# A change to a kernel

A Trainium2 kernel in raw Bass. Each change is traced through the code before it is run; then its result is given, and at the end why.

## The reference

~~~python
import numpy as np
import jax
import jax.numpy as jnp
def _softmax(x, axis=-1):
    return jax.nn.softmax(x, axis=axis)
def _gelu(x):
    return jax.nn.gelu(x, approximate=True)
def _silu(x):
    return jax.nn.silu(x)
def _sigmoid(x):
    return jax.nn.sigmoid(x)
def _layernorm(x, axis=-1, eps=1e-05):
    m = jnp.mean(x, axis=axis, keepdims=True)
    v = jnp.var(x, axis=axis, keepdims=True)
    return (x - m) / jnp.sqrt(v + eps)
def _scatter_add(tgt, idx, src, axis=0):
    return tgt.at[idx].add(src)
def _segment_sum(src, seg, n):
    return jax.ops.segment_sum(src, seg, n)
kernel_name = 'mk_cond_resid_d1_seqx_r2_f87d8e'
def setup_inputs(seed: int=0):
    np.random.seed(seed)
    _w = jnp.asarray
    def _rec_inputs():
        import jax
        import jax.numpy as jnp
        _rk = jax.random.key(seed)
        x = -7.109e-05 + 0.9999 * jax.random.normal(jax.random.fold_in(_rk, 1), (128, 128, 1024), jnp.float32)
        _lenS = 128 - jax.random.randint(jax.random.fold_in(_rk, 7), (128,), 0, max(1, 128 // 4) + 1, jnp.int32)
        _lenS2 = 128 - jax.random.randint(jax.random.fold_in(_rk, 8), (128,), 0, max(1, 128 // 4) + 1, jnp.int32)
        itok_B_0_7 = jax.random.randint(jax.random.fold_in(_rk, 11), (128,), 0, 8, jnp.int32)
        return (x, itok_B_0_7)
    x, itok_B_0_7 = _rec_inputs()
    def _L0_cond_setup():
        import jax, jax.numpy as jnp
        import numpy as np
        B, C, D, T, N_SUBJECTS = (128, 128, 128, 1024, 8)
        key = jax.random.key(seed)
        kx, ks, kw = jax.random.split(key, 3)
        x = jax.random.normal(kx, (B, C, T), dtype=jnp.float32)
        subjects = jax.random.randint(ks, (B,), 0, N_SUBJECTS, dtype=jnp.int64)
        weights = jax.random.normal(kw, (N_SUBJECTS, C, D), dtype=jnp.float32) * (1.0 / C ** 0.5)
        return {'x': x, 'subjects': subjects, 'weights': weights}
    _L0_cond_all = _L0_cond_setup()
    _L0_cond_in = {k: v for k, v in _L0_cond_all.items() if k in ('weights',)}
    del _L0_cond_all
    return {'x': x, 'itok_B_0_7': itok_B_0_7, 'L0_cond_weights': _L0_cond_in['weights']}
def reference(x, itok_B_0_7, L0_cond_weights):
    import jax
    import jax.numpy as jnp
    def _L0_cond_ref(x, subjects, weights):
        import jax, jax.numpy as jnp
        import numpy as np
        B, C, D, T, N_SUBJECTS = (128, 128, 128, 1024, 8)
        w = weights[subjects]
        out = jnp.einsum('bct,bcd->bdt', x, w)
        return out
    x = x + _L0_cond_ref(x, itok_B_0_7, L0_cond_weights)
    return x
_drawn_inputs = setup_inputs
def setup_inputs(seed=0):
    import zlib
    import numpy as np
    out = dict(_drawn_inputs(seed))
    spreads = {}
    factors = {}
    for name, (base, spread) in spreads.items():
        noise = np.random.default_rng([zlib.crc32(name.encode()), seed]).standard_normal(out[name].shape)
        drawn = base * np.exp(spread * noise) if base else spread * noise
        out[name] = jnp.asarray(drawn.astype(out[name].dtype))
    for name, factor in factors.items():
        out[name] = (out[name] * factor).astype(out[name].dtype)
    return out
~~~

## The kernel

This version passes the check below.

~~~python
import numpy as np
import concourse.bass as bass
from concourse import mybir
from contextlib import ExitStack
PSUM_BANK_COLS = 512
DMA_INC = 16
SLOTS = 12
PICK_AHEAD = 4
PRODUCTS = 2
def subject_residual_kernel(nc, x, subjects, weights, out):
    f32, i32 = mybir.dt.float32, mybir.dt.int32
    B, C, T = x.shape
    S, _, D = weights.shape
    assert C == D == nc.NUM_PARTITIONS
    H, R = C // 2, 2
    TILES = B // 2
    LAPS, REST = divmod(TILES, SLOTS)
    assert LAPS and SLOTS % PRODUCTS == 0 and REST % PRODUCTS == 0 and REST == PICK_AHEAD
    BANKS = T // PSUM_BANK_COLS
    LOW, HIGH = slice(0, H), slice(H, C)
    add = mybir.AluOpType.add
    x_of_tile = x.rearrange("(n a) (h r) t -> n (a h) (r t)", a=2, r=R)
    out_of_tile = out.rearrange("(n a) (h r) t -> n (a h) (r t)", a=2, r=R)
    with ExitStack() as ctx:
        x_ring = ctx.enter_context(nc.sbuf_tensor("x_ring", [C, SLOTS, R, T], f32))
        weight_halves = ctx.enter_context(nc.sbuf_tensor("weight_halves", [C, S // 2, R, D], f32))
        weight_bank = ctx.enter_context(nc.sbuf_tensor("weight_bank", [C, S, R, D], f32))
        weight_ring = ctx.enter_context(nc.sbuf_tensor("weight_ring", [C, SLOTS, R, D], f32))
        crossed = ctx.enter_context(nc.sbuf_tensor("crossed", [C, 2, T], f32))
        subject_row = ctx.enter_context(nc.sbuf_tensor("subject_row", [1, B], i32))
        product = [[ctx.enter_context(nc.psum_tensor(f"product{i}_{a}", [D, T], f32)) for a in range(2)]
                   for i in range(PRODUCTS)]
        subjects_in = ctx.enter_context(nc.semaphore("subjects_in"))
        weights_in = ctx.enter_context(nc.semaphore("weights_in"))
        bank_low = ctx.enter_context(nc.semaphore("bank_low"))
        bank_high = ctx.enter_context(nc.semaphore("bank_high"))
        x_in = [ctx.enter_context(nc.semaphore(f"x_in{s}")) for s in range(SLOTS)]
        x_out = [ctx.enter_context(nc.semaphore(f"x_out{s}")) for s in range(SLOTS)]
        picked = ctx.enter_context(nc.semaphore("picked"))
        multiplied = ctx.enter_context(nc.semaphore("multiplied"))
        summed = ctx.enter_context(nc.semaphore("summed"))
        copied = ctx.enter_context(nc.semaphore("copied"))
        joined = ctx.enter_context(nc.semaphore("joined"))
        block = ctx.enter_context(nc.Block())
        @block.sync
        def _(sp):
            def load(tile, slot, stored):
                sp.wait_ge(x_out[slot], stored)
                sp.dma_start(x_ring[:, slot, :, :], x_of_tile[bass.ds(tile, 1)]).then_inc(x_in[slot], DMA_INC)
            sp.dma_start(weight_halves[:, :, :, :],
                         weights.rearrange("(i a) (h r) d -> (a h) i (r d)", a=2, r=R)).then_inc(weights_in, DMA_INC)
            for slot in range(SLOTS):
                sp.dma_start(x_ring[:, slot, :, :], x_of_tile[slot]).then_inc(x_in[slot], DMA_INC)
            with sp.Fori(1, LAPS) as lap:
                for slot in range(SLOTS):
                    load(lap * SLOTS + slot, slot, lap * DMA_INC)
            for slot in range(REST):
                load(LAPS * SLOTS + slot, slot, DMA_INC * LAPS)
        @block.vector
        def _(dve):
            def sums(tile, slot):
                low, high = product[slot % PRODUCTS]
                dve.wait_ge(multiplied, tile + 1)
                dve.tensor_tensor(x_ring[LOW, slot, 0, :], low[LOW, :], x_ring[LOW, slot, 0, :], add)
                dve.tensor_tensor(x_ring[HIGH, slot, 0, :], high[HIGH, :], x_ring[HIGH, slot, 0, :], add)
                dve.tensor_tensor(x_ring[LOW, slot, 1, :], low[HIGH, :], x_ring[LOW, slot, 1, :], add).then_inc(summed, 1)
            dve.sem_inc(summed, PRODUCTS)
            dve.wait_ge(weights_in, DMA_INC)
            for i in range(S // 2):
                for place, parity in ((0, 0), (1, 1)):
                    cols = slice(place * H, (place + 1) * H)
                    dve.tensor_copy(weight_bank[LOW, 2 * i, :, cols], weight_halves[LOW, i, :, parity::2])
                    last = dve.tensor_copy(weight_bank[LOW, 2 * i + 1, :, cols], weight_halves[HIGH, i, :, parity::2])
            last.then_inc(bank_low, 1)
            with dve.Fori(0, LAPS) as lap:
                for slot in range(SLOTS):
                    sums(lap * SLOTS + slot, slot)
            for slot in range(REST):
                sums(LAPS * SLOTS + slot, slot)
        @block.scalar
        def _(act):
            def cross(tile, slot):
                act.wait_ge(multiplied, tile + 1)
                act.copy(crossed[HIGH, slot % 2, :], product[slot % PRODUCTS][1][LOW, :]).then_inc(copied, 1)
            def store(tile, slot):
                act.wait_ge(summed, tile + (PRODUCTS + 1))
                act.wait_ge(joined, tile + 1)
                act.dma_start(out_of_tile[bass.ds(tile, 1)], x_ring[:, slot, :, :]).then_inc(x_out[slot], DMA_INC)
            def step(tile, slot):
                act.wait_ge(joined, tile - 1)
                cross(tile, slot)
                store(tile - 1, (slot - 1) % SLOTS)
            act.dma_start(subject_row[0:1, :], subjects.rearrange("(one b) -> one b", one=1)).then_inc(subjects_in, DMA_INC)
            act.sem_inc(copied, PRODUCTS)
            act.wait_ge(weights_in, DMA_INC)
            for i in range(S // 2):
                for place, parity in ((0, 1), (1, 0)):
                    cols = slice(place * H, (place + 1) * H)
                    act.copy(weight_bank[HIGH, 2 * i, :, cols], weight_halves[LOW, i, :, parity::2])
                    last = act.copy(weight_bank[HIGH, 2 * i + 1, :, cols], weight_halves[HIGH, i, :, parity::2])
            last.then_inc(bank_high, 1)
            cross(0, 0)
            cross(1, 1)
            store(0, 0)
            for slot in range(2, SLOTS):
                act.wait_ge(joined, slot - 1)
                cross(slot, slot)
                store(slot - 1, slot - 1)
            with act.Fori(1, LAPS) as lap:
                for slot in range(SLOTS):
                    step(lap * SLOTS + slot, slot)
            for slot in range(REST):
                step(LAPS * SLOTS + slot, slot)
            store(TILES - 1, REST - 1)
            for slot in range(SLOTS):
                act.wait_ge(x_out[slot], DMA_INC * (LAPS + (slot < REST)))
        @block.gpsimd
        def _(pool):
            def pick(tile, slot):
                for a, half in enumerate((LOW, HIGH)):
                    subject = pool.value_load(subject_row[0:1, bass.ds(tile * 2 + a, 1)], min_val=0, max_val=S - 1)
                    done = pool.tensor_copy(weight_ring[half, slot, :, :], weight_bank[half, bass.ds(subject, 1), :, :])
                done.then_inc(picked, 1)
            def join(tile, slot):
                pool.wait_ge(copied, tile + (PRODUCTS + 1))
                pool.tensor_tensor(x_ring[HIGH, slot, 1, :], crossed[HIGH, slot % 2, :], x_ring[HIGH, slot, 1, :],
                                   add).then_inc(joined, 1)
            pool.wait_ge(subjects_in, DMA_INC)
            pool.wait_ge(bank_low, 1)
            pool.wait_ge(bank_high, 1)
            for tile in range(PICK_AHEAD):
                pick(tile, tile)
            with pool.Fori(0, LAPS) as lap:
                for slot in range(SLOTS):
                    join(lap * SLOTS + slot, slot)
                    pick(lap * SLOTS + (slot + PICK_AHEAD), (slot + PICK_AHEAD) % SLOTS)
            for slot in range(REST):
                join(LAPS * SLOTS + slot, slot)
        @block.tensor
        def _(pe):
            def multiply(tile, slot, landed):
                pe.wait_ge(picked, tile + 1)
                pe.wait_ge(summed, tile + 1)
                pe.wait_ge(copied, tile + 1)
                pe.wait_ge(x_in[slot], landed)
                for n in range(BANKS):
                    cols = slice(n * PSUM_BANK_COLS, (n + 1) * PSUM_BANK_COLS)
                    for r in range(R):
                        for a, half in enumerate((LOW, HIGH)):
                            last = pe.matmul(product[slot % PRODUCTS][a][:, cols], weight_ring[half, slot, r, :],
                                             x_ring[half, slot, r, cols], start=r == 0, stop=r == R - 1,
                                             tile_position=(a * H, 0))
                last.then_inc(multiplied, 1)
            with pe.Fori(0, LAPS) as lap:
                for slot in range(SLOTS):
                    multiply(lap * SLOTS + slot, slot, lap * DMA_INC + DMA_INC)
            for slot in range(REST):
                multiply(LAPS * SLOTS + slot, slot, DMA_INC * (LAPS + 1))
def kernel(x, itok_B_0_7, L0_cond_weights):
    import concourse.bacc as bacc
    from concourse.bass_utils import run_bass_kernel_spmd
    nc = bacc.Bacc("TRN2", target_bir_lowering=False, num_devices=1)
    arrays = {"x": np.ascontiguousarray(x), "subjects": np.ascontiguousarray(itok_B_0_7),
              "weights": np.ascontiguousarray(L0_cond_weights)}
    given = [nc.dram_tensor(name, a.shape, mybir.dt.from_np(a.dtype), kind="ExternalInput").ap()
             for name, a in arrays.items()]
    out = nc.dram_tensor("out", arrays["x"].shape, mybir.dt.float32, kind="ExternalOutput").ap()
    subject_residual_kernel(nc, *given, out)
    return run_bass_kernel_spmd(nc, [arrays], core_ids=[0]).results[0]["out"]
~~~

## The check

Each version is built for the chip and then run in the instruction-level simulator with its race detector on. The run must end, and the outputs must be finite and agree with the reference within bounds. A version can fail by a data race, a semaphore race, a deadlock, NaN or inf, wrong values, a read of memory that it has not written, or a refusal by the build. The simulator fills memory that was never written with NaN and refuses most reads of bytes that still belong to an earlier tile. The race detector takes semaphore waits and drains, with what follows from them, as order. Queue order serves between TensorE's matmuls and transposes, except in the row-tile case below; on another engine it does not order a compute instruction's write after an earlier compute instruction's read, whatever the distance. It also counts as data races, when nothing orders them, two engines on one PSUM bank and 32-partition quadrant, reads included; two matmuls from different row tiles of one tiling mode into one bank and quadrant; and two Pool instructions in which different Q7 cores both read or both write the same 16 partitions, the cores being counted from each operand's start partition. A wait on an engine's compute instruction covers its earlier compute instructions. Most reads of SBUF or PSUM bytes last written under another tensor's name are refused, padding included.

## Change 1, to the kernel above

~~~diff
--- before.py
+++ after.py
@@ -15,9 +15,11 @@
     H, R = C // 2, 2
     TILES = B // 2
     LAPS, REST = divmod(TILES, SLOTS)
-    assert LAPS and SLOTS % PRODUCTS == 0 and REST % PRODUCTS == 0 and REST == PICK_AHEAD
+    assert LAPS and SLOTS % PRODUCTS == 0 and REST % PRODUCTS == 0 and REST == PICK_AHEAD > PRODUCTS
     BANKS = T // PSUM_BANK_COLS
     LOW, HIGH = slice(0, H), slice(H, C)
+    EVEN, ODD = slice(0, H), slice(H, D)
+    EVENS, ODDS = slice(0, S, 2), slice(1, S, 2)
     add = mybir.AluOpType.add
     x_of_tile = x.rearrange("(n a) (h r) t -> n (a h) (r t)", a=2, r=R)
     out_of_tile = out.rearrange("(n a) (h r) t -> n (a h) (r t)", a=2, r=R)
@@ -26,13 +28,17 @@
         weight_halves = ctx.enter_context(nc.sbuf_tensor("weight_halves", [C, S // 2, R, D], f32))
         weight_bank = ctx.enter_context(nc.sbuf_tensor("weight_bank", [C, S, R, D], f32))
         weight_ring = ctx.enter_context(nc.sbuf_tensor("weight_ring", [C, SLOTS, R, D], f32))
-        crossed = ctx.enter_context(nc.sbuf_tensor("crossed", [C, 2, T], f32))
+        eye = ctx.enter_context(nc.sbuf_tensor("eye", [C, H], f32))
         subject_row = ctx.enter_context(nc.sbuf_tensor("subject_row", [1, B], i32))
         product = [[ctx.enter_context(nc.psum_tensor(f"product{i}_{a}", [D, T], f32)) for a in range(2)]
                    for i in range(PRODUCTS)]
         subjects_in = ctx.enter_context(nc.semaphore("subjects_in"))
         weights_in = ctx.enter_context(nc.semaphore("weights_in"))
+        eye_zero = ctx.enter_context(nc.semaphore("eye_zero"))
+        eye_low = ctx.enter_context(nc.semaphore("eye_low"))
+        eye_high = ctx.enter_context(nc.semaphore("eye_high"))
         bank_low = ctx.enter_context(nc.semaphore("bank_low"))
+        eyes_added = ctx.enter_context(nc.semaphore("eyes_added"))
         bank_high = ctx.enter_context(nc.semaphore("bank_high"))
         x_in = [ctx.enter_context(nc.semaphore(f"x_in{s}")) for s in range(SLOTS)]
         x_out = [ctx.enter_context(nc.semaphore(f"x_out{s}")) for s in range(SLOTS)]
@@ -40,7 +46,6 @@
         multiplied = ctx.enter_context(nc.semaphore("multiplied"))
         summed = ctx.enter_context(nc.semaphore("summed"))
         copied = ctx.enter_context(nc.semaphore("copied"))
-        joined = ctx.enter_context(nc.semaphore("joined"))
         block = ctx.enter_context(nc.Block())
         @block.sync
         def _(sp):
@@ -56,90 +61,83 @@
                     load(lap * SLOTS + slot, slot, lap * DMA_INC)
             for slot in range(REST):
                 load(LAPS * SLOTS + slot, slot, DMA_INC * LAPS)
+        @block.gpsimd
+        def _(pool):
+            pool.memset(eye[:, :], 0.0).then_inc(eye_zero, 1)
+            pool.wait_ge(eye_zero, 1)
+            for begin, made in ((0, eye_low), (H, eye_high)):
+                half = slice(begin, begin + H)
+                pool.affine_select(eye[half, :], eye[half, :], pattern=[[-1, H]], base=0, channel_multiplier=1,
+                                   compare_op=mybir.AluOpType.not_equal, fill=1.0).then_inc(made, 1)
         @block.vector
         def _(dve):
+            def bank(half, source, subjects_of):
+                return dve.tensor_copy(
+                    weight_bank[half, subjects_of, :, :].rearrange("h i r (q k) -> h i r q k", q=2),
+                    weight_halves[source, :, :, :].rearrange("h i r (k q) -> h i r q k", q=2))
+            def add_eye(half, row, columns):
+                cells = weight_bank[half, :, row, columns]
+                return dve.tensor_tensor(cells, cells, eye[half, :].rearrange("h (s k) -> h s k", s=1).broadcast_to(
+                    (H, S, H)), add)
+            def pick(tile, slot):
+                for a, half in enumerate((LOW, HIGH)):
+                    subject = dve.value_load(subject_row[0:1, bass.ds(tile * 2 + a, 1)], min_val=0, max_val=S - 1)
+                    done = dve.tensor_copy(weight_ring[half, slot, :, :], weight_bank[half, bass.ds(subject, 1), :, :])
+                return done
             def sums(tile, slot):
                 low, high = product[slot % PRODUCTS]
                 dve.wait_ge(multiplied, tile + 1)
                 dve.tensor_tensor(x_ring[LOW, slot, 0, :], low[LOW, :], x_ring[LOW, slot, 0, :], add)
-                dve.tensor_tensor(x_ring[HIGH, slot, 0, :], high[HIGH, :], x_ring[HIGH, slot, 0, :], add)
-                dve.tensor_tensor(x_ring[LOW, slot, 1, :], low[HIGH, :], x_ring[LOW, slot, 1, :], add).then_inc(summed, 1)
+                dve.tensor_tensor(x_ring[HIGH, slot, 1, :], high[HIGH, :], x_ring[HIGH, slot, 1, :], add).then_inc(summed, 1)
             dve.sem_inc(summed, PRODUCTS)
             dve.wait_ge(weights_in, DMA_INC)
-            for i in range(S // 2):
-                for place, parity in ((0, 0), (1, 1)):
-                    cols = slice(place * H, (place + 1) * H)
-                    dve.tensor_copy(weight_bank[LOW, 2 * i, :, cols], weight_halves[LOW, i, :, parity::2])
-                    last = dve.tensor_copy(weight_bank[LOW, 2 * i + 1, :, cols], weight_halves[HIGH, i, :, parity::2])
-            last.then_inc(bank_low, 1)
+            bank(LOW, LOW, EVENS)
+            bank(LOW, HIGH, ODDS).then_inc(bank_low, 1)
+            dve.wait_ge(eye_low, 1)
+            dve.wait_ge(bank_low, 1)
+            add_eye(LOW, 1, ODD)
+            dve.wait_ge(eye_high, 1)
+            dve.wait_ge(bank_high, 1)
+            add_eye(HIGH, 0, EVEN).then_inc(eyes_added, 1)
+            dve.wait_ge(eyes_added, 1)
+            dve.wait_ge(subjects_in, DMA_INC)
+            for tile in range(PICK_AHEAD):
+                pick(tile, tile).then_inc(picked, 1)
             with dve.Fori(0, LAPS) as lap:
                 for slot in range(SLOTS):
                     sums(lap * SLOTS + slot, slot)
+                    pick(lap * SLOTS + (slot + PICK_AHEAD), (slot + PICK_AHEAD) % SLOTS)
             for slot in range(REST):
                 sums(LAPS * SLOTS + slot, slot)
         @block.scalar
         def _(act):
-            def cross(tile, slot):
+            def bank(half, source, subjects_of):
+                return act.copy(
+                    weight_bank[half, subjects_of, :, :].rearrange("h i r (q k) -> h i r q k", q=2),
+                    weight_halves[source, :, :, :].rearrange("h i r (k q) -> h i r q k", q=2))
+            def step(tile, slot):
+                low, high = product[slot % PRODUCTS]
                 act.wait_ge(multiplied, tile + 1)
-                act.copy(crossed[HIGH, slot % 2, :], product[slot % PRODUCTS][1][LOW, :]).then_inc(copied, 1)
-            def store(tile, slot):
+                act.copy(x_ring[LOW, slot, 1, :], low[HIGH, :])
+                act.copy(x_ring[HIGH, slot, 0, :], high[LOW, :]).then_inc(copied, 1)
+                act.wait_ge(copied, tile + (PRODUCTS + 1))
                 act.wait_ge(summed, tile + (PRODUCTS + 1))
-                act.wait_ge(joined, tile + 1)
                 act.dma_start(out_of_tile[bass.ds(tile, 1)], x_ring[:, slot, :, :]).then_inc(x_out[slot], DMA_INC)
-            def step(tile, slot):
-                act.wait_ge(joined, tile - 1)
-                cross(tile, slot)
-                store(tile - 1, (slot - 1) % SLOTS)
             act.dma_start(subject_row[0:1, :], subjects.rearrange("(one b) -> one b", one=1)).then_inc(subjects_in, DMA_INC)
             act.sem_inc(copied, PRODUCTS)
             act.wait_ge(weights_in, DMA_INC)
-            for i in range(S // 2):
-                for place, parity in ((0, 1), (1, 0)):
-                    cols = slice(place * H, (place + 1) * H)
-                    act.copy(weight_bank[HIGH, 2 * i, :, cols], weight_halves[LOW, i, :, parity::2])
-                    last = act.copy(weight_bank[HIGH, 2 * i + 1, :, cols], weight_halves[HIGH, i, :, parity::2])
-            last.then_inc(bank_high, 1)
-            cross(0, 0)
-            cross(1, 1)
-            store(0, 0)
-            for slot in range(2, SLOTS):
-                act.wait_ge(joined, slot - 1)
-                cross(slot, slot)
-                store(slot - 1, slot - 1)
-            with act.Fori(1, LAPS) as lap:
+            bank(HIGH, LOW, EVENS)
+            bank(HIGH, HIGH, ODDS).then_inc(bank_high, 1)
+            with act.Fori(0, LAPS) as lap:
                 for slot in range(SLOTS):
                     step(lap * SLOTS + slot, slot)
             for slot in range(REST):
                 step(LAPS * SLOTS + slot, slot)
-            store(TILES - 1, REST - 1)
             for slot in range(SLOTS):
                 act.wait_ge(x_out[slot], DMA_INC * (LAPS + (slot < REST)))
-        @block.gpsimd
-        def _(pool):
-            def pick(tile, slot):
-                for a, half in enumerate((LOW, HIGH)):
-                    subject = pool.value_load(subject_row[0:1, bass.ds(tile * 2 + a, 1)], min_val=0, max_val=S - 1)
-                    done = pool.tensor_copy(weight_ring[half, slot, :, :], weight_bank[half, bass.ds(subject, 1), :, :])
-                done.then_inc(picked, 1)
-            def join(tile, slot):
-                pool.wait_ge(copied, tile + (PRODUCTS + 1))
-                pool.tensor_tensor(x_ring[HIGH, slot, 1, :], crossed[HIGH, slot % 2, :], x_ring[HIGH, slot, 1, :],
-                                   add).then_inc(joined, 1)
-            pool.wait_ge(subjects_in, DMA_INC)
-            pool.wait_ge(bank_low, 1)
-            pool.wait_ge(bank_high, 1)
-            for tile in range(PICK_AHEAD):
-                pick(tile, tile)
-            with pool.Fori(0, LAPS) as lap:
-                for slot in range(SLOTS):
-                    join(lap * SLOTS + slot, slot)
-                    pick(lap * SLOTS + (slot + PICK_AHEAD), (slot + PICK_AHEAD) % SLOTS)
-            for slot in range(REST):
-                join(LAPS * SLOTS + slot, slot)
         @block.tensor
         def _(pe):
             def multiply(tile, slot, landed):
-                pe.wait_ge(picked, tile + 1)
                 pe.wait_ge(summed, tile + 1)
                 pe.wait_ge(copied, tile + 1)
                 pe.wait_ge(x_in[slot], landed)
@@ -151,6 +149,7 @@
                                              x_ring[half, slot, r, cols], start=r == 0, stop=r == R - 1,
                                              tile_position=(a * H, 0))
                 last.then_inc(multiplied, 1)
+            pe.wait_ge(picked, PICK_AHEAD)
             with pe.Fori(0, LAPS) as lap:
                 for slot in range(SLOTS):
                     multiply(lap * SLOTS + slot, slot, lap * DMA_INC + DMA_INC)
~~~

### Trace

1. Hunks in order.
- The assert gains `> PRODUCTS`; EVEN, ODD, EVENS, ODDS are added.
- `crossed` is replaced by `eye` [128, 64] f32.
- Semaphores `eye_zero`, `eye_low`, `eye_high`, `eyes_added` are added; `joined` is removed.
- Pool only builds `eye`.
- DVE: 5-dim `bank` copies, `add_eye`, `pick` moved in, `sums` cut to two adds.
- ACT: `bank` copies for HIGH; `step` copies PSUM straight into `x_ring` and stores; prologue and `joined` waits go.
- PE: the per-tile `picked` wait becomes one `pe.wait_ge(picked, PICK_AHEAD)`.

2. Constants. TILES=64, LAPS=5, REST=4, and 4 == 4 > 2 holds. PSUM stays four tensors of two banks. Tile t uses product t%2, since SLOTS is even. SBUF shrinks by 8 KiB and grows by 256 B per partition.

3. `eye`. The memset increments `eye_zero` and Pool waits on it. Each select reads and writes the same half from the same start partition, so the cores match within an instruction, and the two selects touch disjoint partitions 0-63 and 64-127. With the channel counted from the operand's start, the expression is p − k, kept where nonzero and filled with 1.0 at p = k: an identity per half. The Trainium skill does not say whether the channel is relative to the operand's start; if it were absolute, the HIGH half would stay zero and values would be wrong. This remains a small open risk.

4. Bank layout. `weight_halves[(a h), i, r, d]` holds subject 2i+a, channel 2h+r. Source `(k q)` gives d = 2k+q and destination `(q k)` gives column 64q+k. So both halves now have even d in columns 0-63 and odd d in 64-127. `bank(LOW, LOW, EVENS)` and `bank(LOW, HIGH, ODDS)` fill all eight subjects, likewise for HIGH. Each operand has four free dims (i, r, q, k), which fits the 4-D tensor layout named in the Trainium skill, "SBUF — State Buffer". Whether the ScalarE copy builder accepts four is not in the printed lines; on the destination (q k) and r are contiguous.

5. Values. Product row k<64 is d=2k, row 64+k is d=2k+1.
- `x_ring[LOW,0] += low[LOW]`: d=2h plus x, right.
- `x_ring[HIGH,1] += high[HIGH]`: d=2h+1 plus x, right.
- `act.copy(x_ring[LOW, slot, 1], low[HIGH])` needs the residual inside the product. `add_eye(LOW, 1, ODD)` adds 1 at row (h, r=1), column 64+h, that is c=d=2h+1. Right.
- `act.copy(x_ring[HIGH, slot, 0], high[LOW])`: `add_eye(HIGH, 0, EVEN)` adds 1 at c=d=2h. Right.
No residual is counted twice: LOW even and HIGH odd columns get no eye.

6. Setup order on DVE. `add_eye(LOW…)` reads what both DVE copies wrote; `dve.wait_ge(bank_low, 1)` waits on the second and covers the first. `add_eye(HIGH…)` follows `bank_high` and `eye_high`. Both SBUF inputs start at the same partition, 0 or 64. Picks follow `dve.wait_ge(eyes_added, 1)`, which covers both adds, and `subjects_in`. `weight_bank` is never written again.

7. PSUM collisions. DVE and ACT run concurrently on tile t. DVE reads `low` quadrants 0-1 and `high` quadrants 2-3; ACT reads `low` 2-3 and `high` 0-1. The bank × quadrant sets are disjoint, which "PSUM — Partial Sum Buffer" states runs clean. The two row tiles write different tensors. PE reuse: `summed` and `copied` both start at 2, and tile j raises them to j+3. `multiply(t)` waits for t+1, so tile t−2 is fully read. Tile 2 waits for 3 (tile 0); tile 63 waits for 64 (tile 61). The increments sit on the last instruction of each pair and cover the first.

8. `x_ring` writes. DVE writes (LOW,0) and (HIGH,1); ACT writes (LOW,1) and (HIGH,0): disjoint bytes. Both follow `multiplied >= tile+1`, which follows PE's reads and the `x_in` wait. The store waits `copied` and `summed` ≥ tile+3, that is this tile's own increments; ACT's wait on its own copy orders the DMA read. Reload waits `x_out[slot]` ≥ 16·lap. ACT's copy into slot s in lap 1 follows `multiplied`, `x_in`, the load, `x_out`, and the earlier store. The chain holds, so the `joined` waits protected only `crossed` and the join.

9. Does PE see pick(t) without the per-tile wait? Tiles 0-3: four increments bring `picked` to 4, met before the loop. For t ≥ 4, DVE order is sums(0), pick(4), sums(1), pick(5), … so pick(t) follows sums(t−4) and precedes sums(t−3) and sums(t−2). `multiply(t)` waits `summed >= t+1`, the increment of sums(t−2). A wait on an engine's compute instruction covers its earlier compute instructions. Tile 4: summed ≥ 5 is sums(2), after pick(4). Tile 12 (slot 0, lap 1): sums(10), after pick(12), issued behind sums(8). Tile 63: sums(61) in the tail, after pick(63) behind sums(59). Covered on every trip.

10. Overwriting `weight_ring`. pick(t+4) writes slot (t+4)%12, last read by multiply(t−8). It follows `dve.wait_ge(multiplied, tile + 1)`, so tile t and all earlier matmuls are done. Write after write on the slot: pick(t−8) precedes sums(t−10), awaited by PE at multiply(t−8), then `multiplied`, awaited by DVE. The largest subject index is 63·2+1 = 127, in bounds.

11. Same-engine hazards on DVE. sums(t) in slot s and sums(t+12) are linked through `summed`, the store, `x_out`, load, `x_in`, `multiplied`. The two adds in one `sums` touch different partitions, each with one PSUM input. The copies in `pick` are partition-disjoint.

12. Semaphore counts. `picked` ends at 4 with a single wait for the full value. The `sem_inc` of 2 comes before any engine increment on its queue, unchanged by the diff. `copied` and `summed` each have one incrementing engine and end at 66; the largest wait is 63+3 = 66. Final `x_out`: slots 0-3 get six stores (96), the rest five (80), matching `LAPS + (slot < REST)`.

13. Deadlock. multiply(0) needs picked 4, summed 1, copied 1, x_in 16, all supplied by setup. step(t) needs multiply(t) and sums(t); sums(t) needs multiply(t); multiply(t) needs tile t−2 only and a load waiting on store t−12. Every dependency points backwards. ACT's `bank_high` needs only `weights_in`.

14. Forecast. No fault follows from the printed lines. The riskiest new access is PE's read of `weight_ring` without a per-tile `picked` wait; `pe.wait_ge(summed, tile + 1)` closes it, because sums(t−2) follows pick(t) on DVE. What remains open is the builder's acceptance of the four-free-dim copies and the channel counting in the HIGH select. The version is expected to pass.

Verdict before the run: it passes the check (chance of passing: 77 in 100).

### Result

The version passed the check. It also gave the right result on a Trainium2 chip.

## Why change 1 passed

A near version failed with a data race:

~~~text
RaceCondition: Single-core race (core 0)
READ(weight_bank) without proper synchronization with prior op WRITE(weight_bank) which is DVE instruction #1, but this READ is only synchronized with DVE instructions through #0.
Prior Instruction I-192 : DVE TensorCopy wait:S[weights_in]>=16 out=[dt.float32@weight_bank_set:[[2048, 64], [512, 4], [1, 256]]] in=[dt.float32@weight_halves_set:[[1024, 64], [128, 8], [1, 2], [2, 64]]] 
Current Instruction I-195 : DVE TensorTensor wait:S[eye_low]>=1 out=[dt.float32@weight_bank_set+192:[[2048, 64], [256, 8], [1, 64]]] in=[dt.float32@weight_bank_set+192:[[2048, 64], [256, 8], [1, 64]], dt.float32@eye_set:[[64, 64], [0, 8], [1, 64]]] op=AluOpType.add 
~~~

From that version to this one:

~~~diff
--- before.py
+++ after.py
@@ -38,4 +38,6 @@
         eye_low = ctx.enter_context(nc.semaphore("eye_low"))
         eye_high = ctx.enter_context(nc.semaphore("eye_high"))
+        bank_low = ctx.enter_context(nc.semaphore("bank_low"))
+        eyes_added = ctx.enter_context(nc.semaphore("eyes_added"))
         bank_high = ctx.enter_context(nc.semaphore("bank_high"))
         x_in = [ctx.enter_context(nc.semaphore(f"x_in{s}")) for s in range(SLOTS)]
@@ -91,10 +93,12 @@
             dve.wait_ge(weights_in, DMA_INC)
             bank(LOW, LOW, EVENS)
-            bank(LOW, HIGH, ODDS)
+            bank(LOW, HIGH, ODDS).then_inc(bank_low, 1)
             dve.wait_ge(eye_low, 1)
+            dve.wait_ge(bank_low, 1)
             add_eye(LOW, 1, ODD)
             dve.wait_ge(eye_high, 1)
             dve.wait_ge(bank_high, 1)
-            add_eye(HIGH, 0, EVEN)
+            add_eye(HIGH, 0, EVEN).then_inc(eyes_added, 1)
+            dve.wait_ge(eyes_added, 1)
             dve.wait_ge(subjects_in, DMA_INC)
             for tile in range(PICK_AHEAD):
~~~

The most fragile place is the setup on DVE, where three steps touch `weight_bank` in a row on one engine: the `bank` copies write it, `add_eye` reads and rewrites it, and `pick` reads it. The rule comes from the message and from the Trainium skill, "VectorE: DVE Perf Modes": a read after a write on the same engine is not made safe by queue order, and a semaphore removes the hazard.

The near version lacked that semaphore. I-192, the first DVE copy, is `bank(LOW, LOW, EVENS)`. I-195 is `add_eye(LOW, 1, ODD)`, at offset 192 = 128 + 64, row 1 and the odd columns, and it waited only on `eye_low`. This version adds `.then_inc(bank_low, 1)` to the second copy and `dve.wait_ge(bank_low, 1)`, which covers both copies. In the earlier kernel `pool.wait_ge(bank_low, 1)` protected the reader.

The page is milder than the message: it lists one intervening DVE op as a cure, and `bank(LOW, HIGH, ODDS)` stands between the named pair. That second copy directly precedes the add, but it reads from partition 64 and the add reads from partition 0. By the page's model, a Vector instruction whose input starts in another quadrant than the last one read starts only when every earlier Vector instruction has finished. Harm on a chip is therefore not shown for either pair (not run); the detector does not count this as order.

`dve.wait_ge(eyes_added, 1)` does the same for `pick`; no run isolates it. The removed per-tile `picked` wait is replaced by `pe.wait_ge(summed, tile + 1)`.

The trace in hindsight. The forecast was right. Step 6 decided it: it named `dve.wait_ge(bank_low, 1)` and `dve.wait_ge(eyes_added, 1)`, the waits that the near version lacked. Step 9 closed the removed `picked` wait with correct counts. Step 14 ranked PE's read of `weight_ring` as the riskiest access, while the failure shown by a run lies in the DVE setup. Steps 3 and 4 rested on builder behaviour that is not printed, and said so. The result settles both: the rearranged copies built, appearing in I-192 as three free dims on the source and two on the destination, and the right values in the simulator and on the chip show that both halves of `eye` hold an identity.

To carry over. When a change moves a reader onto the engine that wrote its input, check that a wait that covers the last writer, or an explicit drain, still stands between them, since the cross-engine wait that used to give the order leaves with the moved block.
